# A change to a kernel

A Trainium2 kernel in raw Bass. Each change is traced through the code before it is run; then its result is given, and at the end why.

## The inputs

From the reference program:

~~~python
kernel_name = 'mk_xattn_ffn_d2_seqx_r8_82fae3'
~~~

The reference program's inputs, by name, type and shape:

~~~text
x: float32 [64, 128, 128]
ctx_1024: float32 [64, 120, 128]
L0_xattn_W: float32 [128, 128]
L0_xattn_b: float32 [128]
L0_ffn_gate_w: float32 [128, 8]
L0_ffn_sh_gate: float32 [128, 256]
L0_ffn_sh_up: float32 [128, 256]
L0_ffn_sh_down: float32 [256, 128]
L0_ffn_rt_gate: float32 [8, 128, 256]
L0_ffn_rt_up: float32 [8, 128, 256]
L0_ffn_rt_down: float32 [8, 256, 128]
L1_xattn_Wq: float32 [128, 128]
L1_xattn_bq: float32 [128]
L1_xattn_Wk: float32 [128, 128]
L1_xattn_bk: float32 [128]
L1_xattn_Wv: float32 [128, 128]
L1_xattn_bv: float32 [128]
L1_ffn_W_in: float32 [2040, 128]
L1_ffn_b_in: float32 [2040]
L1_ffn_W_out: float32 [128, 2040]
~~~

## The kernel

This version passes the check below. Parts that the changes do not touch are left out, as marked.

~~~python
from contextlib import ExitStack
import numpy as np
import concourse.bass as bass
from concourse import mybir
F32 = mybir.dt.float32
F32R = mybir.dt.float32r
BF16 = mybir.dt.bfloat16
I32 = mybir.dt.int32
ALU = mybir.AluOpType
ACT = mybir.ActivationFunctionType
AX = mybir.AxisListType
P = 128
B = 64
KEYS = 120
G = 4
NG = B // G
W = G * P
KW = G * KEYS
XB = 4
E = 8
FI = 256
FC = FI // P
HALVES = 2
HGS = (8, 8)
G0 = (0, 8)
HG = HGS[0]
# ... lines 27 to 29 left out
HRS = tuple(n // G for n in HTILES)
R0 = (0, HRS[0])
NR = sum(HRS)
HR = HRS[0]
MB, MT = HBS[0], HTILES[0]
QUADS = ((0, 4), (4, 3), (7, 1), (8, 4), (12, 4))
TREES = 8
# ... lines 37 to 55 left out
    before = np.triu(np.ones((P, P), np.float32), 1) - 1.0
# ... lines 57 to 70 left out
def program(nc, x, ctx_kv, ctx_t, w0, b0, gate, sh_gate, sh_up, sh_down, rt_gate, rt_up, rt_down,
# ... lines 72 to 74 left out
    rows2 = nc.dram_tensor("rows2", (B, P, P), F32, kind="Internal").ap()
    with ExitStack() as ctx:
        def sb(name, shape, dt=F32):
            return ctx.enter_context(nc.sbuf_tensor(name, shape, dt))
        def sem(name):
            return ctx.enter_context(nc.semaphore(name))
        def sems(name, n):
            return [sem(f"{name}{i}") for i in range(n)]
# ... lines 83 to 89 left out
        before = sb("before", [P, P], BF16)
# ... lines 91 to 113 left out
        SCORE = sb("SCORE", [P, B])
        POS = sb("POS", [P, B], I32)
        EXPERTS = sb("EXPERTS", [P, NR], I32)
# ... lines 117 to 126 left out
        TREE_W, EXPERT_W = 4 * 2 * TREES * P, E * 2 * FI + E * FC * P
        WORK = TREE_W + EXPERT_W
# ... lines 129 to 131 left out
        class Cut:
            def __init__(self, start, end):
                self.at, self.end = start, end
            def take(self, name, n, parts=P, dt=F32):
                size = n if dt != BF16 else n // 2
                t = nc.alloc_sbuf_tensor_at(name, [parts, n], dt, offset=arena_base + 4 * self.at)
                self.at += -(-size // 8) * 8
                assert self.at <= self.end, name
                return t[:, :]
            def two(self, name, n, parts=P, dt=F32):
                return [self.take(f"{name}{i}", n, parts, dt) for i in range(2)]
        def bank(i, n=512, parts=P):
            return PS[0:parts, 512 * i:512 * i + n]
        IDENT = WA[:, C_ID:C_ID + P]
        COUNTS_IN = ((bank(3, HBS[0] * E), bank(0, HBS[0] * E)),
                     (bank(7, HBS[1] * E), bank(7, 2 * HBS[1] * E)[:, HBS[1] * E:]))
        NODES = 2 * TREES * P
        cut = Cut(0, TREE_W // 2)
        win_f, wout_f = cut.take("win_f", NODES), cut.take("wout_f", NODES)
        cut = Cut(0, TREE_W // 2)
        win_l, wout_l = cut.take("win_l", NODES, dt=F32R), cut.take("wout_l", NODES, dt=F32R)
        cut = Cut(TREE_W // 2, TREE_W)
        win_h, wout_h = cut.take("win_h", NODES, dt=F32R), cut.take("wout_h", NODES, dt=F32R)
        cut = Cut(TREE_W // 2, TREE_W)
        SGU_h, SGU_l = (cut.take(n, 2 * FI, dt=F32R) for n in ("SGU_h", "SGU_l"))
# ... lines 157 to 162 stand in the diff
        cut = Cut(WORK, ARENA)
        xs += cut.two("xsb", W)
        scatter_end = cut.at
        ctx_rows = cut.two("ctx_rows", W, KEYS)
        ctxT = cut.two("ctxT", KW)
        xn = cut.take("xn", W)
        xnT = cut.take("xnT", W)
        K0T = cut.take("K0T", KW)
        prob = cut.take("prob", KW)
        probT = cut.take("probT", W, KEYS)
        xn2 = cut.take("xn2", W)
        LGT = cut.take("LGT", W)
        s_act = cut.take("s_act", FC * W)
        zeros = cut.take("zeros", P)
        lead = cut.take("lead", MB * E)
        onehot = cut.take("onehot", MB * E)
        slot = cut.take("slot", MB * E)
        counts = cut.take("counts", MB * E)
# ... lines 181 to 191 left out
        packed = cut.take("packed", HR)
        onehot_b = cut.take("onehot_b", MB * E, dt=BF16)
        cut = Cut(scatter_end, ARENA)
# ... lines 195 to 205 left out
        cut = Cut(WORK, scatter_end)
        x4T_h = cut.take("x4T_h", W, dt=F32R)
        x4T_l = cut.take("x4T_l", W, dt=F32R)
        cut = Cut(TREE_W, WORK)
# ... lines 210 to 212 left out
        cut = Cut(scatter_end, ARENA)
# ... lines 214 to 216 left out
        x_in, c_in, ct_in = sems("x_in", 2), sems("c_in", 2), sems("ct_in", 2)
        w_id, w_tree, w_exp = sem("w_id"), sem("w_tree"), sem("w_exp")
        w_att, w_late = sem("w_att"), sem("w_late")
        m_step, m_ps, m_done = sem("m_step"), sem("m_ps"), sem("m_done")
        w0_step, gate_step, gate_done = sem("w0_step"), sem("gate_step"), sem("gate_done")
        lg_step, a_vb = sem("lg_step"), sem("a_vb")
        cast_done, zero_done, zeroed, half_done, ones_done, tree_hi, tree_split = (
            sem(n) for n in ("cast_done", "zero_done", "zeroed", "half_done", "ones_done", "tree_hi", "tree_split"))
        (a_k0_ps, a_k0, a_k1_ps, a_k1, a_v_ps, a_v, a_st1, a_mv1, a_ve1, a_rs1, a_xn, a_xnT_ps, a_xnT,
         a_s_ps, a_max, a_exp, a_pT_ps, a_pT, a_pv_ps, a_rec, a_x1, a_st2, a_mv2, a_ve2, a_rs2, a_xn2, a_rows,
         a_x2T_ps, a_x2h, a_x2l, a_g_ps, a_gT, a_lgT_ps,
         a_lg) = (sem(n) for n in (
             "a_k0_ps", "a_k0", "a_k1_ps", "a_k1", "a_v_ps", "a_v", "a_st1", "a_mv1", "a_ve1", "a_rs1", "a_xn",
             "a_xnT_ps", "a_xnT", "a_s_ps", "a_max", "a_exp", "a_pT_ps", "a_pT", "a_pv_ps", "a_rec",
             "a_x1", "a_st2", "a_mv2", "a_ve2", "a_rs2", "a_xn2", "a_rows", "a_x2T_ps", "a_x2h", "a_x2l",
             "a_g_ps", "a_gT", "a_lgT_ps", "a_lg"))
        s_gu_ps, s_sil, s_act_d, s_y_ps, s_add, s_w_hi, s_w = (
            sem(n) for n in ("s_gu_ps", "s_sil", "s_act_d", "s_y_ps", "s_add", "s_w_hi", "s_w"))
# ... lines 235 to 241 stand in the diff
        y_in, stored = sems("y_in", 2), sems("stored", 2)
        (c_idx, c_x2, c_st3, c_mv3, c_ve3, c_rs3, c_xn3, c_xnT_ps, c_xnT, c_s_ps, c_max, c_shift, c_exp,
         c_sum, c_pT_ps, c_pT, c_pv_ps, c_rec, c_x3, c_st4, c_mv4, c_ve4, c_rs4, c_xn4, c_x4T_ps, c_x4h, c_x4l) = (
             sem(n) for n in (
                 "c_idx", "c_x2", "c_st3", "c_mv3", "c_ve3", "c_rs3", "c_xn3", "c_xnT_ps", "c_xnT",
                 "c_s_ps", "c_max", "c_shift", "c_exp", "c_sum", "c_pT_ps", "c_pT", "c_pv_ps", "c_rec", "c_x3", "c_st4",
                 "c_mv4", "c_ve4", "c_rs4", "c_xn4", "c_x4T_ps", "c_x4h", "c_x4l"))
        t_in, t_dec, t_mask, t_silu, t_hi, t_hi_dve, t_lo, t_out, t_acc, t_accT, t_res = (sem(n) for n in (
            "t_in", "t_dec", "t_mask", "t_silu", "t_hi", "t_hi_dve", "t_lo", "t_out", "t_acc", "t_accT", "t_res"))
        block = ctx.enter_context(nc.Block())
        def cols(a, start, n):
            return a[:, start:start + n] if isinstance(start, int) else a[:, bass.ds(start, n)]
        def tile(a, j, n=P):
            return a[:, j * n:(j + 1) * n]
        def by_tile(a, n=P):
            return a.rearrange("p (t n) -> p t n", n=n)
        def slots(tensors, r, h, n=G):
# ... lines 259 to 264 stand in the diff
        def experts_of(eng, r):
            word = eng.value_load(cols(EXPERTS, r, 1)[0:1, :], min_val=0, max_val=E ** G - 1)
            return [(word // E ** t) % E for t in range(G)]
        def first(g):
            return isinstance(g, int) and g == 0
        def below(g, n):
# ... lines 271 to 278 stand in the diff
            return 2 + pair_tiles(r, 1)
        DVE_TREE = 1
        ROUTES = {HG - 1: "choose0", HG + 1: "choose1", HG + 2: "choose2", HG + 3: "count", NG + 1: "pack", NG + 2: "all"}
        SCATTER_FROM = HG + 4
        CALLS = [0, 6, 12, 18, 24, 30, 32]
        def phase_a(body):
            def stage(n):
                return n if 0 <= n < NG else None
            for f in range(NG + 3):
                k = f - SCATTER_FROM
                body(stage(f), stage(f - 1), stage(f - 2), stage(f - 3), f % 2,
                     range(CALLS[k], CALLS[k + 1]) if 0 <= k < len(CALLS) - 1 else (), ROUTES.get(f))
        def turned_by_act(g):
            return HG + 1 <= g <= HG + 3
        def quad_of(m):
            return [q for q, (start, n) in enumerate(QUADS) if start <= m < start + n][0]
        def ends_quad(m):
            return m is not None and m + 1 in [start + n for start, n in QUADS]
        def half_of(q):
            return 0 if QUADS[q][0] < HG else 1
        V_POOL = HG + 4
        FIRST_EARLY = HR + 2
        def c_bank(h, n, b):
            return 7 if below(h, n) else b
        def phase_c(eng, body):
            body(0, 0, None)
            with eng.Fori(0, NG // 2 - 2) as i:
                body(2 * i + 1, 1, i)
                body(2 * i + 2, 0, i)
            for g in range(NG - 3, NG):
# ... lines 309 to 314 left out
        LATE_W = [(SGU[:, 0:FI], sh_gate), (SGU[:, FI:], sh_up),
                  (by_tile(SD[:, :]), sh_down.rearrange("(c i) h -> i c h", c=FC)), (GATE[:, :], gate),
                  (WA[:, C_IN:], const[:, C_IN:C_RANK]), (c_rout[:, :], const[:, C_RANK:C_END]), (b_in_c[:, :], b_in)]
        @block.sync
        def _(sp):
            for u in range(2):
                sp.sem_inc(r_out[u], 16)
                sp.sem_inc(stored[u], 16)
            def load_group(g, u):
                sp.dma_start(by_tile(cols(X, g * W, W)),
                             x[bass.ds(g * G, G), :, :].rearrange("b s d -> s b d")).then_inc(x_in[u], 16)
                sp.dma_start(by_tile(ctxT[u], KEYS),
                             ctx_t[bass.ds(g * G, G), :, :].rearrange("b d s -> d b s")).then_inc(ct_in[u], 16)
            def load_context(g, u):
                sp.dma_start(by_tile(ctx_rows[u]),
                             ctx_kv[bass.ds(g * G, G), :, :].rearrange("b s d -> s b d")).then_inc(c_in[u], 16)
            load_group(0, 0)
            sp.wait_ge(w_att, 16 * len(ATT_W))
# ... lines 333 to 335 left out
            for dst, src in LATE_W:
                sp.dma_start(dst, src).then_inc(w_late, 16)
            sp.wait_ge(a_k1_ps, 1)
            load_group(2, 0)
            gate_up = WGU.rearrange("p (e n) -> p e n", e=E)
            def zero_slots(h, start):
                n = HTILES[h] // 2
                sp.dma_start(x_sorted[h][start * P:(start + n) * P, :].rearrange("(t p) d -> p t d", p=P),
                             zeros.unsqueeze(1).to_broadcast([P, n, P])).then_inc(zeroed, 16)
            def load_later(g):
                if g == 4:
                    zero_slots(0, 0)
                if g == 5:
                    zero_slots(0, HTILES[0] // 2)
                if g == 6:
                    zero_slots(1, 0)
                if g == 7:
                    zero_slots(1, HTILES[1] // 2)
                if g == 8:
                    sp.dma_start(win_f, w_in).then_inc(w_tree, 16)
                if g == 9:
                    sp.dma_start(by_tile(wout_f), w_out.rearrange("(c i) h -> i c h", c=2 * TREES)).then_inc(w_tree, 16)
                if g == 10:
                    sp.dma_start(gate_up[:, :, 0:FI], rt_gate.rearrange("e h i -> h e i")).then_inc(w_exp, 16)
                if g == 11:
                    sp.dma_start(gate_up[:, :, FI:], rt_up.rearrange("e h i -> h e i")).then_inc(w_exp, 16)
                if g == 12:
# ... lines 363 to 372 stand in the diff
                    sp.wait_ge(a_pv_ps, g + 1)
                    load_context(g + 2, g % 2)
                if g < NG - 3:
                    sp.wait_ge(a_k1_ps, g + 2)
                    load_group(g + 3, (g + 1) % 2)
                sp.wait_ge(a_xn2, g + 1)
                sp.dma_start(rows2[g * G:(g + 1) * G, :, :].rearrange("b s d -> s b d"),
                             by_tile(xn2)).then_inc(a_rows, 16)
            sp.wait_ge(zero_done, 1)
            for g in range(NG):
                if g == HG:
                    for k in range(XB):
                        load_rows(k)
                if g == HG + 4:
                    load_rows(4)
                if g == HG + 5:
                    load_rows(5)
                    load_rows(6)
                if g == HG + 6:
                    load_rows(7)
                if g == HG + 7:
                    load_rows(8)
                    load_rows(9)
                load_later(g)
                a_body(g)
            def r_load(r, u, h):
                sp.dma_start(by_tile(xs_in[u]),
                             slots(x_sorted, r, h)).then_inc(r_in[u], 16)
            def r_next(r, u, h):
                sp.wait_ge(r_xT_ps, r + 1)
                r_load(r + 2, u, h)
            all_scattered(sp, HG)
# ... lines 405 to 416 stand in the diff
                    r_next(2 * i + u, u, 1)
            with sp.Fori(0, NG // 2) as i:
                for u in range(2):
                    sp.wait_ge(t_res, 2 * i + u + 1)
                    sp.dma_start(out[bass.ds((2 * i + u) * G, G), :, :].rearrange("b s d -> s b d"),
                                 by_tile(res[u])).then_inc(stored[u], 16)
            for u in range(2):
                sp.wait_ge(stored[u], 16 * (NG // 2 + 1))
            sp.wait_ge(a_rows, 16 * NG)
            sp.wait_ge(zeroed, 16 * 4)
        @block.gpsimd
        def _(pool):
            pool.memset(neg_half[:, :], -0.5).then_inc(half_done, 1)
            pool.memset(eps[:, :], EPS).then_inc(half_done, 1)
            pool.memset(zeros, 0.0).then_inc(zero_done, 1)
            pool.memset(all_ones[:, :], 1.0).then_inc(ones_done, 1)
            pool.wait_ge(half_done, 2)
            def rstd(s, g, mv_done, ve_done, rs_done):
                pool.wait_ge(mv_done, g + 1)
                pool.tensor_tensor(ve[:, s, :], mv[:, s, :, 1], eps[:, :], ALU.add).then_inc(ve_done, 1)
                pool.wait_ge(ve_done, g + 1)
                pool.tensor_tensor(rs[:, s, :], ve[:, s, :], neg_half[:, :], ALU.pow).then_inc(rs_done, 1)
            def scale(k):
                v = k % XB
                pool.wait_ge(k_in[v], 16 * (k // XB + 1))
                pool.tensor_tensor(by_tile(xs[v]), by_tile(xs[v]),
# ... lines 443 to 455 stand in the diff
                if calls and calls[0] == 0:
                    pool.wait_ge(zeroed, 16 * 4)
                    pool.wait_ge(scored, 1)
                    scale(0)
                    pool.wait_ge(placed, 1)
                half = (len(calls) + 1) // 2
                for t in calls[:half]:
                    scatter(t, 0, HG)
                if g is not None and g < V_POOL:
                    pool.wait_ge(a_v, g + 1)
                    row = by_tile(cols(V, g * W, W))
                    pool.tensor_tensor(row, row, bvr[:, :].unsqueeze(1).to_broadcast([KEYS, G, P]),
                                       ALU.add).then_inc(a_vb, 1)
                if g is not None:
                    rstd(1, g, a_mv2, a_ve2, a_rs2)
                for t in calls[half:]:
# ... lines 472 to 481 stand in the diff
                pool.sem_inc(pool_passed, 1)
                for j in range(G):
                    pool.indirect_dma_start(tile(ys[u], j), None, y_sorted[half],
                                            bass.IndirectOffsetOnAxis(ap=idx[:, u, j:j + 1], axis=0)
                                            ).then_inc(y_in[u], 16)
            all_scattered(pool, NG)
            for u in range(2):
                pool.wait_ge(r_out[u], 16 * (len(range(u, HR, 2)) + 1))
            gather(0, 0, 0)
            gather(1, 1, 0)
            rstd(0, 0, c_mv3, c_ve3, c_rs3)
            gather(2, 0, 0)
            rstd(1, 0, c_mv4, c_ve4, c_rs4)
            rstd(0, 1, c_mv3, c_ve3, c_rs3)
            for u in range(2):
                pool.wait_ge(r_out[u], 16 * (NR // 2 + 1))
            def c_body(g, u, half):
                if not last(g, 2):
                    rstd(0, g + 2, c_mv3, c_ve3, c_rs3)
                    if not last(g, 3):
                        gather(g + 3, 1 - u, half)
                if not last(g, 1):
                    rstd(1, g + 1, c_mv4, c_ve4, c_rs4)
            c_body(0, 0, 0)
            with pool.Fori(0, HG // 2 - 2) as i:
                c_body(2 * i + 1, 1, 0)
                c_body(2 * i + 2, 0, 0)
            with pool.Fori(HG // 2 - 2, NG // 2 - 2) as i:
                c_body(2 * i + 1, 1, 1)
                c_body(2 * i + 2, 0, 1)
            for g in range(NG - 3, NG):
                c_body(g, g % 2, 1)
        @block.scalar
        def _(act):
# ... lines 516 to 521 stand in the diff
            def score(h):
                act.wait_ge(top_done, (3, 5)[h])
                act.activation(SCORE[:, B0[h]:B0[h] + HBS[h]], top[:, 0:HBS[h]], ACT.Sigmoid).then_inc(scored, 1)
            def evac_keys(f):
                act.wait_ge(a_k1_ps, f + 1)
                if first(f):
                    act.wait_ge(m_done, 1)
                act.activation(cols(KT, f * KW, KW), bank(0, KW), ACT.Identity, bias=bmc[:, :]).then_inc(a_k1, 1)
            def a_body(f, g, l, m, u, calls=(), route=None):
                if m is not None:
                    q = quad_of(m)
                    at = (m - QUADS[q][0]) * 32
                    act.wait_ge(a_g_ps, m + 1)
                    if q and at == 0:
                        act.wait_ge(a_lgT_ps, q)
                    act.activation(LGT[at:at + 32, :], bank(2, W, 32), ACT.Copy).then_inc(a_gT, 1)
                if g is not None:
                    act.wait_ge(a_max, g + 1)
                    if not first(g):
# ... lines 541 to 546 left out
                if first(g):
                    evac_keys(0)
                if l is not None:
                    act.wait_ge(a_x2T_ps, l + 1)
                    if not first(l):
                        act.wait_ge(a_g_ps, l)
                    act.activation(xn2T_h, bank(2), ACT.Copy).then_inc(a_x2h, 1)
                if f is not None:
# ... lines 555 to 559 left out
                    if route == "count":
                        act.wait_ge(r_cnt, 1)
                        act.activation(et(counts), by_tile(COUNTS_IN[0][1], E).rearrange("p t e -> p e t"), ACT.Copy)
                        act.activation(ahead, COUNTS_IN[0][0], ACT.Copy).then_inc(r_read, 1)
                    act.wait_ge(a_xnT_ps, f + 1)
                    act.activation(xnT, bank(2), ACT.Identity, bias=1.0).then_inc(a_xnT, 1)
                if l is not None:
                    act.wait_ge(s_gu_ps, l + 1)
                    if not first(l):
# ... lines 569 to 573 left out
                if f is not None and not first(f):
# ... lines 575 to 581 left out
            def c_xnT_evac(h):
                act.wait_ge(c_xnT_ps, h + 1)
                if not first(h):
                    act.wait_ge(c_s_ps, h)
                act.activation(xn3T, bank(c_bank(h, 2, 5)), ACT.Identity, bias=1.0).then_inc(c_xnT, 1)
            def c_softmax(h):
                act.wait_ge(c_shift, h + 1)
                act.activation(prob1, prob1, ACT.Exp, scale=SCALE).then_inc(c_exp, 1)
            def c_pT_evac(h):
                act.wait_ge(c_pT_ps, h + 1)
                if not first(h):
                    act.wait_ge(c_pv_ps, h)
                act.activation(prob1T, bank(c_bank(h, 1, 5), W, KEYS), ACT.Copy).then_inc(c_pT, 1)
            def c_x4_high(h):
                act.wait_ge(c_x4T_ps, h + 1)
                act.activation(x4T_h, bank(7), ACT.Copy).then_inc(c_x4h, 1)
            def r_silu(r, v):
                n = pair_tiles(r, v)
                act.wait_ge(r_gu_ps, 2 * r + v + 1)
                pair = by_tile(PS[:, 512 * (1 + 2 * v):512 * (1 + 2 * v + n)], 512)
                act.activation(by_tile(sg[v][:, 0:n * FI], FI), pair[:, :, 0:FI], ACT.Silu).then_inc(r_sg, 1)
            def r_evac_y(r, u, stores, h):
                act.wait_ge(r_y_ps, 2 * r + 2)
                act.wait_ge(r_out[u], 16 * (stores + 1))
                n = unit_tiles(r)
                act.activation(yo[u][:, 0:n * P], bank(6, n * P), ACT.Copy).then_inc(r_y, 1)
                act.wait_ge(r_y, r + 1)
                act.dma_start(slots(y_sorted, r, h, n),
# ... lines 610 to 635 stand in the diff
                q = TREES * g + p
                if not below(q, 2):
                    act.wait_ge(t_lo, 2 * q - 2)
                for c in range(2):
                    act.wait_ge(t_mask, 2 * q + c + 1)
                    act.activation(tile(sil[p % 2], c, W), bank(2 * (p % 2) + c), ACT.Silu,
                                   bias=b_in_c[:, 2 * p + c:2 * p + c + 1]).then_inc(t_silu, 1)
                if p == DVE_TREE:
                    return
                if not below(q, 2):
                    act.wait_ge(t_out, 2 * q - 2)
                for c in range(2):
                    act.wait_ge(t_silu, 2 * q + c + 1)
                    act.activation(tile(sil_h[p % 2], c, W), tile(sil[p % 2], c, W), ACT.Copy).then_inc(t_hi, 1)
            def t_acc_evac(g):
                act.wait_ge(t_out, 2 * TREES * (g + 1))
                if not first(g):
                    act.wait_ge(t_acc, g)
                act.activation(accT, bank(4), ACT.Copy).then_inc(t_accT, 1)
            def c_body(g, u, stores):
                for p in range(TREES):
# ... lines 657 to 659 left out
                    if p == 0 and not first(g):
                        t_acc_evac(g - 1)
                    if not last(g, 1):
                        if p == 1:
                            c_softmax(g + 1)
                        if p == 3:
                            c_pT_evac(g + 1)
                    if not last(g, 2):
                        if p == 5:
                            c_xnT_evac(g + 2)
            phase_c(act, c_body)
            t_acc_evac(NG - 1)
        @block.tensor
        def _(pe):
            def turn(dst, src, rows, n, signal):
                for j in range(G):
                    i = pe.transpose(dst[0:n, j * rows:(j + 1) * rows], tile(src, j, n), IDENT[0:rows, 0:rows])
                i.then_inc(signal, 1)
            def r_turn(r, u):
                pe.wait_ge(r_in[u], 16 * (r // 2 + 1))
                turn(bank(0), xs_in[u], P, P, r_xT_ps)
# ... lines 681 to 696 left out
            def a_count(h):
                if h == 0:
                    pe.wait_ge(cast_done, 1)
                    pe.wait_ge(ones_done, 1)
                    pe.wait_ge(s_add, HG + 1)
# ... lines 702 to 709 left out
            def project_keys(f, u):
                pe.wait_ge(ct_in[u], 16 * (f // 2 + 1))
                if first(f):
# ... lines 713 to 716 left out
            def a_body(f, g, l, m, u, calls=(), route=None):
                if g is not None:
                    pe.wait_ge(a_xnT, g + 1)
                    pe.wait_ge(a_k0, g + 1)
                    if not first(g):
# ... lines 722 to 726 left out
                if first(g):
# ... lines 728 to 730 left out
                elif f is not None:
                    project_keys(f, u)
                if route == "all":
                    pe.wait_ge(a_gT, NG)
                    turn(bank(5), LGT, P, P, a_lgT_ps)
                if m is not None:
                    pe.wait_ge(s_act_d, m + 1)
                    pe.wait_ge(a_v, min(m + 3, NG))
                    s_down(0)
                if l is not None:
                    pe.wait_ge(a_xn2, l + 1)
                    pe.wait_ge(a_xnT, min(l + 2, NG))
                    if not first(l):
                        pe.wait_ge(a_gT, l)
                    turn(bank(2), xn2, P, P, a_x2T_ps)
                if m is not None:
                    s_down(2).then_inc(s_y_ps, 1)
                if route == "all":
                    pe.wait_ge(a_k1, NG)
                    r_turn(0, 0)
                    a_count(1)
                    pe.wait_ge(w_exp, 48)
                    pe.wait_ge(routed, 1)
# ... lines 754 to 759 stand in the diff
                if first(g):
                    project_keys(f, u)
                if l is not None:
                    if first(l):
                        pe.wait_ge(s_w, 1)
                    pe.wait_ge(a_x2h, l + 1)
                    for n in range(2 * FC):
                        w = slice(n * P, (n + 1) * P)
                        pe.matmul(bank(4 + n), SGU_l[:, w], xn2T_h, start=True, stop=False)
                        pe.matmul(bank(4 + n), SGU_h[:, w], xn2T_h, start=False, stop=False)
                if g is not None:
                    pe.wait_ge(c_in[1 - u], 16 * (g // 2 + 1))
                    pe.wait_ge(a_pT, g + 1)
                    for j in range(G):
                        i = pe.matmul(tile(bank(1), j), tile(probT, j), tile(ctx_rows[1 - u], j),
                                      start=True, stop=True)
                    i.then_inc(a_pv_ps, 1)
                if route == "count":
                    pe.wait_ge(a_k0, f + 1)
                    a_count(0)
                if f is not None:
                    pe.wait_ge(a_xn, f + 1)
                    if first(f):
# ... lines 783 to 798 left out
                if f is not None:
# ... lines 800 to 803 left out
                    if first(f):
# ... lines 805 to 809 left out
                if f is not None and not first(f):
# ... lines 811 to 814 left out
                if l is not None:
                    if first(l):
                        pe.wait_ge(gate_done, 1)
                    pe.wait_ge(a_xnT, f + 1 if f is not None else NG)
                    pe.matmul(bank(2), GATE_hl, xn2T_h, start=True, stop=False)
                    pe.matmul(bank(2), GATE_hl, xn2T_l, start=False, stop=True).then_inc(a_g_ps, 1)
# ... lines 821 to 836 left out
            def c_values(h):
                pe.wait_ge(c_pT, h + 1)
                if first(h):
                    pe.wait_ge(a_vb, V_POOL)
                if not below(h, 2):
                    pe.wait_ge(t_res, h - 1)
                for j in range(G):
                    i = pe.matmul(tile(bank(c_bank(h, 1, 6)), j), tile(prob1T, j), cols(V, h * W + j * P, P),
                                  start=True, stop=True)
                i.then_inc(c_pv_ps, 1)
            def c_turn_x4(h):
                pe.wait_ge(c_xn4, h + 1)
                turn(bank(7), xn_c, P, P, c_x4T_ps)
            pe.wait_ge(s_add, NG)
            pe.wait_ge(a_rows, 16 * NG)
            def r_down(r, v, experts):
                pe.wait_ge(r_act, 2 * r + v + 1)
                for t in range(pair_tiles(r, v)):
                    for c in range(FC):
                        i = pe.matmul(tile(bank(6), 2 * v + t), tile(ract[v], FC * t + c),
                                      cols(WD, experts[2 * v + t] * (FC * P) + c * P, P), start=(c == 0), stop=(c == FC - 1))
                i.then_inc(r_y_ps, 1)
            def r_body(r, u, was, now=None, end=False):
# ... lines 860 to 870 stand in the diff
                    if r == FIRST_EARLY + 3:
                        c_scores(0)
                    if r == FIRST_EARLY + 5:
                        c_values(0)
                    if r == FIRST_EARLY + 7:
                        c_turn_x4(0)
                if not first(r):
                    pe.wait_ge(r_y, r)
                r_down(r, 0, now)
                if end:
                    return now
                r_gate_up(q + 3, 1, r + 1, 1 - u)
                return now, coming
            r_gate_up(1, 1, 0, 0)
            r_body(0, 0, None, first_experts)
            with pe.Fori(0, HR // 2 - 1) as i:
                now, coming = r_body(2 * i + 1, 1, experts_of(pe, 2 * i))
                r_body(2 * i + 2, 0, now, coming)
            pe.wait_ge(routed, 2)
            now, coming = experts_of(pe, HR - 2), None
            for r in range(HR - 1, NR - 1):
                now, coming = r_body(r, r % 2, now, coming)
                if r == FIRST_EARLY + 2:
                    c_turn_x(0)
                if r == FIRST_EARLY + 4:
                    c_turn_prob(0)
            now = r_body(NR - 1, 1, now, coming, end=True)
            r_down(NR - 1, 1, now)
# ... lines 899 to 918 left out
            def t_output(g, p):
                q = TREES * g + p
                if p == 0 and not first(g):
                    pe.wait_ge(t_accT, g)
                for c in range(2):
                    pe.wait_ge(t_lo, 2 * q + c + 1)
                    hi, lo = tile(wout_h, 2 * p + c), tile(wout_l, 2 * p + c)
# ... lines 926 to 930 left out
            def c_body(g, u, stores):
                for p in range(TREES):
                    if p == 3 and not first(g):
# ... lines 934 to 936 left out
                    if p + 1 < TREES:
                        t_logits(g, p + 1)
                    if p == 7 and not last(g, 1):
                        c_turn_x4(g + 1)
                    t_path(g, p)
                    if not last(g, 1):
                        if p == 0:
                            c_scores(g + 1)
                        if p == 3:
                            c_turn_prob(g + 1)
                        if p == 4:
                            c_values(g + 1)
                    if not last(g, 2):
                        if p == 5:
                            c_turn_x(g + 2)
                    if p:
                        t_output(g, p - 1)
                    elif not first(g):
# ... lines 955 to 963 stand in the diff
            turn(bank(6), accT, P, P, t_acc)
        @block.vector
        def _(dve):
            def stats(s, g, st_done, mv_done):
                dve.sem_inc(dve_passed, 1)
                for j in range(G):
                    i = dve.bn_stats(st[:, s, j, :], cols(X, g * W + j * P, P))
                i.then_inc(st_done, 1)
                dve.wait_ge(st_done, g + 1)
                dve.sem_inc(dve_passed, 1)
                for j in range(G):
                    i = dve.bn_aggr(mv[:, s, j, :], st[:, s, j, :])
                i.then_inc(mv_done, 1)
            def normalise(s, g, rs_done, dst, done):
                dve.wait_ge(rs_done, g + 1)
                for j in range(G):
                    i = dve.tensor_scalar(tile(dst, j), cols(X, g * W + j * P, P), mv[:, s, j, 0:1],
# ... lines 981 to 987 left out
            def split_trees_high():
                dve.wait_ge(w_tree, 32)
                dve.tensor_copy(win_h, win_f)
                dve.tensor_copy(wout_h, wout_f).then_inc(tree_hi, 1)
            def split_trees_low(lo, f32, hi):
                dve.wait_ge(tree_hi, 1)
                dve.tensor_tensor(lo, f32, hi.bitcast(F32), ALU.subtract).then_inc(tree_split, 1)
# ... lines 995 to 1042 left out
            def a_body(f, g, l, m, u, calls=(), route=None):
                if g is not None:
                    dve.wait_ge(a_s_ps, g + 1)
                    dve.tensor_reduce(nmax[:, :], by_tile(bank(1, KW), KEYS), AX.X, ALU.max,
                                      negate=True).then_inc(a_max, 1)
                if first(g):
                    take_merged()
                if l is not None:
                    if not first(l):
# ... lines 1052 to 1076 left out
                if first(f):
                    centre(w_id, w0_step, 1, W0, b0c, b0d, W0C)
                if f is not None:
                    if not first(f):
                        dve.wait_ge(a_xnT_ps, f)
                    normalise(0, f, a_rs1, xn, a_xn)
                if first(f):
# ... lines 1084 to 1096 left out
                if f is not None and f >= V_POOL:
                    dve.wait_ge(a_v_ps, f + 1)
                    dve.tensor_tensor(by_tile(cols(V, f * W, W)), by_tile(bank(3, W, KEYS)),
# ... lines 1100 to 1116 left out
                if first(g):
# ... lines 1118 to 1133 left out
            def a_choose(q):
# ... lines 1135 to 1150 left out
                if QUADS[q][0] + QUADS[q][1] in (HG, NG):
# ... lines 1152 to 1175 left out
            def a_pack(h):
# ... lines 1177 to 1183 left out
                step(dve.tensor_reduce(packed[:, 0:HRS[h]], by_tile(ex, G), AX.X, ALU.add))
# ... lines 1185 to 1193 left out
            def c_norm3(h):
                if not first(h):
                    dve.wait_ge(c_x4T_ps, 1 if below(h, 2) else h - 1)
                normalise(0, h, c_rs3, xn_c, c_xn3)
            def c_max_scores(h):
                dve.wait_ge(c_s_ps, h + 1)
                dve.tensor_reduce(nmax[:, :], by_tile(bank(7, KW), KEYS), AX.X, ALU.max, negate=True).then_inc(c_max, 1)
                dve.wait_ge(c_max, h + 1)
                if not first(h):
                    dve.wait_ge(c_pT_ps, h)
                dve.tensor_tensor(by_tile(prob1, KEYS), by_tile(bank(7, KW), KEYS),
                                  nmax[:, :].unsqueeze(2).to_broadcast([P, G, KEYS]), ALU.add).then_inc(c_shift, 1)
            def c_attended(h):
                dve.wait_ge(c_exp, h + 1)
                dve.tensor_reduce(ssum[:, :], by_tile(prob1, KEYS), AX.X, ALU.add).then_inc(c_sum, 1)
# ... lines 1209 to 1220 left out
            def c_norm4(h):
                dve.wait_ge(c_xnT_ps, 1 if first(h) else NG if last(h, 1) else h + 2)
# ... lines 1223 to 1226 left out
            def r_mul(r, v):
# ... lines 1228 to 1231 left out
                pair = by_tile(PS[:, 512 * (1 + 2 * v):512 * (1 + 2 * v + n)], 512)
                dve.tensor_tensor(by_tile(ract[v][:, 0:n * FI], FI), by_tile(sg[v][:, 0:n * FI], FI), pair[:, :, FI:],
                                  ALU.mult).then_inc(r_act, 1)
            def c_rows3(h):
                c_add_routed(h, h)
                c_stats3(h)
# ... lines 1238 to 1244 left out
                return coming
            def r_second(r, coming):
                r_weights(r + 1, 1, coming)
                r_mul(r, 1)
            a_first_slots(1)
            coming = r_first(0)
            a_slots(1)
            r_second(0, coming)
            a_pack(1)
            dve.wait_ge(routed, 2)
            with dve.Fori(1, HR - 2) as r:
                coming = r_first(r)
                r_second(r, coming)
            for r in range(HR - 2, NR - 1):
                coming = r_first(r)
                if r == FIRST_EARLY + 1:
                    c_rows3(0)
                if r == FIRST_EARLY + 2:
# ... lines 1263 to 1285 stand in the diff
                if not below(q, 2):
                    dve.wait_ge(t_mask, 2 * q - 2)
                dve.tensor_scalar(dec[p % 2], bank(2 * (p % 2)), b_in_c[:, 2 * p:2 * p + 1], 0.0,
                                  ALU.add, ALU.is_gt).then_inc(t_dec, 1)
            def t_low(g, p):
                q = TREES * g + p
                if p == DVE_TREE:
                    if not first(g):
                        dve.wait_ge(t_out, 2 * q - 2)
                    for c in range(2):
                        dve.wait_ge(t_silu, 2 * q + c + 1)
                        dve.tensor_copy(tile(sil_h[p % 2], c, W), tile(sil[p % 2], c, W)).then_inc(t_hi_dve, 1)
                for c in range(2):
                    if p == DVE_TREE:
                        dve.wait_ge(t_hi_dve, 2 * g + c + 1)
                    else:
                        dve.wait_ge(t_hi, 2 * ((TREES - 1) * g + p - (p > DVE_TREE)) + c + 1)
                    dve.tensor_tensor(tile(sil_l[p % 2], c, W), tile(sil[p % 2], c, W),
                                      tile(sil_h[p % 2], c, W).bitcast(F32), ALU.subtract).then_inc(t_lo, 1)
            def t_result(g, u, stores):
                dve.wait_ge(t_acc, g + 1)
                dve.wait_ge(stored[u], 16 * (stores + 1))
                dve.tensor_tensor(res[u], cols(X, g * W, W), bank(6), ALU.add).then_inc(t_res, 1)
            def c_body(g, u, stores):
                for p in range(TREES):
                    if p:
                        t_low(g, p - 1)
                    elif not first(g):
# ... lines 1314 to 1316 left out
                    elif not last(g, 1):
                        c_x4_low(g + 1)
                        t_decide(g + 1, 0)
                    if p == 3 and not first(g):
                        t_result(g - 1, 1 - u, stores)
# ... lines 1322 to 1330 left out
                    if not last(g, 2):
# ... lines 1332 to 1335 left out
                        if p == 3:
                            c_norm3(g + 2)
            t_decide(0, 0)
            phase_c(dve, c_body)
            t_low(NG - 1, TREES - 1)
            t_result(NG - 1, 1, NG // 2 - 1)
# ... lines 1342 to 1372 left out
~~~

## The check

Each version is built for the chip and then run in the instruction-level simulator with its race detector on. The run must end, and the outputs must be finite and agree with the reference within bounds. A version can fail by a data race, a semaphore race, a deadlock, NaN or inf, wrong values, a read of memory that it has not written, or a refusal by the build. The simulator fills memory that was never written with NaN and refuses most reads of bytes that still belong to an earlier tile.

## Change 1, to the kernel above

~~~diff
--- before.py
+++ after.py
@@ -157,6 +157,8 @@
         xn2T_h, xn2T_l = (cut.take(n, W, dt=F32R) for n in ("xn2T_h", "xn2T_l"))
         GATE_hl = cut.take("GATE_hl", P, dt=F32R)
         xs = cut.two("xsa", W)
+        cut = Cut(TREE_W // 2, TREE_W)
+        late_rows = [cut.take(f"late_rows{i}", W) for i in range(XB)]
         cut = Cut(TREE_W, WORK)
         WGU = cut.take("WGU", E * 2 * FI)
         WD = cut.take("WD", E * FC * P)
@@ -235,7 +237,7 @@
         top_done, route_step, r_oh, r_cnt, r_read, scored, placed, routed, dve_passed, pool_passed = (
             sem(n) for n in ("top_done", "route_step", "r_oh", "r_cnt", "r_read", "scored", "placed", "routed",
                              "dve_passed", "pool_passed"))
-        k_scaled, k_in, scattered = sem("k_scaled"), sems("k_in", XB), sems("scattered", XB)
+        k_scaled, k_late, k_in, scattered = sem("k_scaled"), sem("k_late"), sems("k_in", XB), sems("scattered", XB)
         r_in, r_out = sems("r_in", 2), sems("r_out", 2)
         r_xT_ps, r_xT, r_w, r_gu_ps, r_sg, r_act, r_y_ps, r_y = (sem(n) for n in (
             "r_xT_ps", "r_xT", "r_w", "r_gu_ps", "r_sg", "r_act", "r_y_ps", "r_y"))
@@ -259,6 +261,8 @@
             return tensors[h][bass.ds((r - R0[h]) * W, n * P), :].rearrange("(t p) d -> p t d", p=P)
         def et(a):
             return a.rearrange("p (e t) -> p e t", e=E)
+        def rows_of(k):
+            return late_rows[k - HG - XB] if k >= HG + XB else xs[k % XB]
         def all_scattered(eng, units):
             for v in range(XB):
                 eng.wait_ge(scattered[v], 16 * G * len(range(v, units, XB)))
@@ -271,8 +275,8 @@
             return isinstance(g, int) and g < n
         def last(g, n):
             return isinstance(g, int) and g >= NG - n
-        def last_unit(r):
-            return isinstance(r, int) and r == NR - 1
+        def near_end(r):
+            return isinstance(r, int) and r >= NR - 2
         def pair_tiles(r, v):
             return 1 if v and isinstance(r, int) and r in (HR - 1, NR - 1) else 2
         def unit_tiles(r):
@@ -363,10 +367,12 @@
                     sp.dma_start(by_tile(WD), rt_down.rearrange("e (c i) h -> i (e c) h", c=FC)).then_inc(w_exp, 16)
             def load_rows(k):
                 v, i = k % XB, k // XB
-                if i:
+                if k >= HG + XB:
+                    sp.wait_ge(a_g_ps, NG)
+                elif i:
                     sp.wait_ge(scattered[v], 16 * G * i)
                 sp.wait_ge(a_rows, 16 * (k + 1))
-                sp.dma_start(by_tile(xs[v]), rows2[k * G:(k + 1) * G, :, :].rearrange("b s d -> s b d")
+                sp.dma_start(by_tile(rows_of(k)), rows2[k * G:(k + 1) * G, :, :].rearrange("b s d -> s b d")
                              ).then_inc(k_in[v], 16)
             def a_body(g):
                 if g < NG - 2:
@@ -405,12 +411,10 @@
             sp.wait_ge(a_pv_ps, NG)
             r_load(0, 0, 0)
             r_load(1, 1, 0)
-            for k in range(HG + 2, HG + XB):
+            for k in range(HG + 2, NG):
                 load_rows(k)
             for r in range(HR - 2):
                 r_next(r, r % 2, 0)
-                if r > 2 and HG + XB + r - 3 < NG:
-                    load_rows(HG + XB + r - 3)
             all_scattered(sp, NG)
             with sp.Fori(HR // 2 - 1, NR // 2 - 1) as i:
                 for u in range(2):
@@ -443,13 +447,17 @@
                                    SCORE[:, k * G:(k + 1) * G].unsqueeze(2).to_broadcast([P, G, P]),
                                    ALU.mult).then_inc(k_scaled, 1)
             def scatter(t, h, end):
-                v = (t // G) % XB
-                if t % G == 2 and t // G + 1 < end:
-                    scale(t // G + 1)
-                pool.wait_ge(k_scaled, t // G + 1)
+                k = t // G
+                v = k % XB
+                if t % G == 2 and k + 1 < end:
+                    scale(k + 1)
+                if k < HG + XB:
+                    pool.wait_ge(k_scaled, k + 1)
+                else:
+                    pool.wait_ge(k_late, k - HG - XB + 1)
                 pool.sem_inc(pool_passed, 1)
                 pool.indirect_dma_start(x_sorted[h], bass.IndirectOffsetOnAxis(ap=POS[:, t:t + 1], axis=0),
-                                        tile(xs[v], t % G), None).then_inc(scattered[v], 16)
+                                        tile(rows_of(k), t % G), None).then_inc(scattered[v], 16)
             def a_body(f, g, l, m, u, calls=(), route=None):
                 if f is not None:
                     rstd(0, f, a_mv1, a_ve1, a_rs1)
@@ -472,10 +480,11 @@
                     scatter(t, 0, HG)
             phase_a(a_body)
             pool.wait_ge(scored, 2)
-            scale(HG)
+            for k in range(HG, HG + XB):
+                scale(k)
             pool.wait_ge(placed, 2)
             for t in range(B0[1], B):
-                scatter(t, 1, NG)
+                scatter(t, 1, HG)
             def gather(h, u, half):
                 pool.tensor_copy(idx[:, u, :], cols(POS, h * G, G)).then_inc(c_idx, 1)
                 pool.wait_ge(c_idx, h + 1)
@@ -516,6 +525,13 @@
             for weights, done in ((FIRST_W, w_id), (ATT_W, w_att)):
                 for dst, src in weights:
                     act.dma_start(dst, src).then_inc(done, 16)
+            def scale(k):
+                act.wait_ge(k_in[k % XB], 16 * (k // XB + 1))
+                rows = rows_of(k)
+                for j in range(G):
+                    i = act.activation(tile(rows, j), tile(rows, j), ACT.Identity,
+                                       scale=SCORE[:, k * G + j:k * G + j + 1])
+                i.then_inc(k_late, 1)
             def r_evac_x(r, u):
                 act.wait_ge(r_xT_ps, r + 1)
                 act.activation(xsT[u], bank(0), ACT.Copy).then_inc(r_xT, 1)
@@ -610,26 +626,23 @@
                               by_tile(yo[u][:, 0:n * P])).then_inc(r_out[u], 16)
             def r_body(r, u, stores):
                 r_silu(r, 0)
-                if not last_unit(r):
+                if r < NR - 1:
                     r_evac_x(r + 1, 1 - u)
-                if isinstance(r, int):
-                    if r == FIRST_EARLY + 3:
-                        c_xnT_evac(0)
-                    if r == FIRST_EARLY + 4:
-                        c_softmax(0)
-                    if r == FIRST_EARLY + 5:
-                        c_pT_evac(0)
-                r_silu(r, 1)
-                if not first(r):
-                    r_evac_y(r - 1, 1 - u, stores, 1 if isinstance(r, int) and r > HR else 0)
-            r_body(0, 0, None)
-            with act.Fori(0, HR // 2 - 1) as i:
-                r_body(2 * i + 1, 1, i)
-                r_body(2 * i + 2, 0, i)
-            for r in range(HR - 1, NR):
-                r_body(r, r % 2, (r - 1) // 2)
+                if 1 <= r <= XB:
+                    scale(HG + XB + r - 1)
+                if r == FIRST_EARLY + 3:
+                    c_xnT_evac(0)
+                if r == FIRST_EARLY + 4:
+                    c_softmax(0)
+                if r == FIRST_EARLY + 5:
+                    c_pT_evac(0)
                 if r == FIRST_EARLY + 7:
                     c_x4_high(0)
+                r_silu(r, 1)
+                if r:
+                    r_evac_y(r - 1, 1 - u, stores, 1 if r > HR else 0)
+            for r in range(NR):
+                r_body(r, r % 2, (r - 1) // 2)
             r_evac_y(NR - 1, 1, NR // 2 - 1, 1)
             c_xnT_evac(1)
             def t_silu_high(g, p):
@@ -754,6 +767,7 @@
                     first_experts.extend(experts_of(pe, 0))
                     pe.wait_ge(a_x1, NG)
                     r_gate_up(0, 0, 0, 0)
+                    r_turn(1, 1)
                 if g is not None:
                     pe.wait_ge(a_exp, g + 1)
                     turn(bank(1, W, KEYS), prob, P, KEYS, a_pT_ps)
@@ -860,11 +874,12 @@
                 q = 2 * r
                 if not end:
                     coming = experts_of(pe, r + 1)
-                    r_turn(r + 1, 1 - u)
                 if not first(r):
                     r_down(r - 1, 1, was)
                 if not end:
                     r_gate_up(q + 2, 0, r + 1, 1 - u)
+                    if not near_end(r):
+                        r_turn(r + 2, u)
                 if now is None:
                     now = experts_of(pe, r)
                 if isinstance(r, int):
@@ -955,9 +970,9 @@
                         t_output(g - 1, TREES - 1)
                     if p == TREES - 1 and not last(g, 1):
                         t_logits(g + 1, 0)
-            pe.wait_ge(r_y, NR)
             pe.wait_ge(tree_split, 2)
             t_logits(0, 0)
+            pe.wait_ge(r_y, NR)
             phase_c(pe, c_body)
             t_output(NG - 1, TREES - 1)
             pe.wait_ge(t_accT, NG)
@@ -1263,23 +1278,23 @@
                     c_norm3(0)
                 if r == FIRST_EARLY + 6:
                     c_norm4(0)
-                    c_rows3(1)
                 r_second(r, coming)
                 if r == HR + 1:
                     split_trees_high()
-                if r == FIRST_EARLY + 1:
+                if r == FIRST_EARLY:
                     split_trees_low(win_l, win_f, win_h)
+                if r == FIRST_EARLY + 2:
+                    split_trees_low(wout_l, wout_f, wout_h)
                 if r == FIRST_EARLY + 3:
                     c_max_scores(0)
                 if r == FIRST_EARLY + 4:
-                    split_trees_low(wout_l, wout_f, wout_h)
+                    c_rows3(1)
                 if r == FIRST_EARLY + 5:
                     c_rows4(0)
-                if r == FIRST_EARLY + 6:
-                    c_norm3(1)
             r_mul(NR - 1, 0)
             r_mul(NR - 1, 1)
             c_x4_low(0)
+            c_norm3(1)
             def t_decide(g, p):
                 q = TREES * g + p
                 dve.wait_ge(t_in, q + 1)
~~~

### Trace

**Step 1. Hunks in order.**
- `late_rows`: four fp32 [128, 512] buffers from `TREE_W // 2`.
- `k_late`: a new semaphore. `k_in` keeps XB = 4 members.
- `rows_of(k)`: late buffers for k >= 12, else `xs[k % 4]`.
- `near_end(r)` replaces `last_unit`.
- `load_rows`: k >= 12 waits `a_g_ps` at NG instead of `scattered[v]`, loads `rows_of(k)`, still increments `k_in[v]`.
- SP: units 10..15 load in one run; the staggered loads in the `r_next` loop go.
- Pool `scatter`: `k_late` for k >= 12; `scale` there runs only for 8..11.
- ScalarE: a new `scale` for 12..15 at r = 1..4, and an unrolled `r_body`.
- PE: `r_turn(1, 1)` in phase A; `r_turn(r + 2, u)` after `r_gate_up`; `r_y` wait placed after `t_logits(0, 0)`.
- DVE: `split_trees_low`, `c_rows3(1)` and `c_norm3(1)` move.

**Step 2. Do the bytes of `late_rows` overlap live data?** TREE_W = 4·2·8·128 = 8192 words, so the cut starts at 4096. In that half `SGU_h` and `SGU_l` take 1024 words and `xn2T_h`, `xn2T_l` take 1024. `GATE_hl` (128) and `xsa` (1024) follow, if line 157 continues the same cut, as printed. `late_rows` takes 4·512 = 2048 words, so it covers SGU and xn2T only. The last readers are the shared gate/up matmuls and the two `GATE_hl` matmuls, the second of which carries `a_g_ps`. PE matmuls complete in order, so `sp.wait_ge(a_g_ps, NG)` closes the write-after-read. `win_h` is written over the bytes later, by `split_trees_high` at r = HR + 1. Unit HR's data requires `all_scattered(sp, NG)`, so the scatters have read `late_rows` by then.

**Step 3. Is the ScalarE scale legal and fed?** It is an Identity activation with a [128, 1] fp32 scale from `SCORE`, SBUF to SBUF in place. The Trainium skill's ScalarE page allows a pointer operand as the scale. `score(1)` writes `SCORE` on the same engine; its call line is left out, but Pool's `scored, 2` shows it precedes phase A's end. `i.then_inc(k_late, 1)` sits on the last of four in-order activations, and Pool waits `k - 11` for each k. This is sound.

**Step 4. What does `k_in[v]` count now?** The loads per v are k = v, v+4, v+8, v+12, each adding 16. The waits are `16 * (k // XB + 1)`: 48 for k = 8..11 on Pool, 64 for k = 12..15 on ScalarE. The old `load_rows(12)` waited `scattered[0] >= 16*4*3 = 192`, meaning that unit 8 had been scattered, hence scaled, hence its wait on 48 already passed. So only one load per `k_in[v]` was in flight. The new line replaces that with `a_g_ps`. Does anything else order load k + 4 after load k?

SP by hand: `load_rows(8)` and `load_rows(9)` are issued at g = 15. Then come `a_body(15)`, `all_scattered(sp, HG)` (units 0..7), `a_pv_ps`, two `r_load`s, and the loop k = 10..15.
- k = 10: waits `scattered[2] >= 128` (units 2 and 6, already met by `all_scattered`), then `a_rows`; issues, incrementing `k_in[2]`.
- k = 11: the same with v = 3.
- k = 12: waits `a_g_ps`, `a_rows >= 208`; issues, `k_in[0]`.
- k = 13: issues, `k_in[1]`.
- k = 14: issues, incrementing `k_in[2]`.
- k = 15: issues, incrementing `k_in[3]`.

Between k = 10 and k = 14 no line waits for `k_in[2]` or for a scatter of unit 10. `a_g_ps` comes from PE and does not depend on these loads. Pool's `scale(10)` waits `k_in[2] >= 48`. The count before is 32, and the sixteen increments of load 10 and the sixteen of load 14 can mix to reach 48. The DMA page of the Trainium skill warns of exactly this: two DMAs in flight sharing a semaphore let the wait pass before the earlier one has landed, and completion is not FIFO per issuing engine.

**Step 5. Could another order save it?** For k = 8 against 12, Pool's `scale(8)` comes after `scored, 2`, and nothing it signals is waited on by SP before load 12. `all_scattered(sp, HG)` covers only units 0..7. For 10 against 14 the two issues are nearly adjacent on every schedule. The rest of the kernel keeps one load per semaphore in flight (`x_in`, `c_in`, `r_in` doubled, `k_in` of XB members), or waits for a total (`w_exp, 48`). The suspicion stands: a wait on 48 that different increments can meet, with `scale(10)` possibly touching `xs[2]` early.

**Step 6. `scattered[v]`.** Unit 12's scatters may overlap unit 8's on `scattered[0]`. The waits left on it are totals: `all_scattered(·, NG)` at 256. The wait on 128 for k = 10 precedes unit 10's scatters. No mixing there.

**Step 7. PE turns.** `r_turn(1, 1)` writes bank 0 after `r_gate_up(0, ...)`, which consumes `xsT[0]`; its wait on `r_xT` is in left-out lines. In the loop, `r_turn(r + 2, u)` follows the gate/up of r + 1, which needs `r_evac_x(r + 1)`, so bank 0 is read out on the same condition. The r = HR - 2 trip turns unit HR inside the Fori. That waits for `all_scattered`, hence for ScalarE scales at r = 1..4 and Pool scatters, none of which need PE at r = HR - 2. SP's `r_next(HR - 2)` needs `r_xT_ps >= HR - 1`, already given by an earlier turn. `near_end` stops at r = NR - 2, so the last turn is NR - 1. No cycle appears.

**Step 8. The tail.** `t_logits(0, 0)` before `r_y`: it reuses low banks; `r_down(NR - 1, 0)` waited `r_act`, so silu and multiply have read the first pair's banks. Bank 6 is still guarded by the later `r_y` wait. `c_x4_high(0)` before `r_evac_y(18)` needs `c_turn_x4(0)`, which PE issues before its own `r_y` wait at that r. `c_rows3(1)` at FIRST_EARLY + 4 follows `c_norm3(0)`, which has read the statistics.

**Step 9. Weighing.** Buffers, operands and progress hold. The fault expected first is `k_in[v]`: with the `scattered` wait dropped, loads k and k + 4 are in flight on one semaphore, and Pool's wait at 48 can be met by the later load's increments. The detector should report a semaphore race; a data race on `xs` is the consequence and ranks second.

Verdict before the run: it fails with a semaphore race (chance of passing: 14 in 100).

### Result

The version failed with a semaphore race.

~~~text
SemaphoreRace: Pool (I-744) waits for semaphore $181 k_in2 >= 48, which can be met by SP (I-298) (incremented it to 48) and also by SP (I-310) (incremented it to 64): on hardware the wait may pass after either.
~~~

## Trying a fix

Step 4 found this: I-298 is load 10, reaching 48 on `k_in2`; I-310 is load 14, reaching 64; Pool's I-744 is the wait in `scale(10)`. SP must see 48 before issuing load 14, and likewise for the other late pairs.

~~~diff
--- before.py
+++ after.py
@@ -370,4 +370,5 @@
                 if k >= HG + XB:
                     sp.wait_ge(a_g_ps, NG)
+                    sp.wait_ge(k_in[v], 16 * i)
                 elif i:
                     sp.wait_ge(scattered[v], 16 * G * i)
~~~

For units 12 to 15, `i` is 3, so SP holds each load until its `k_in[v]` is at 48; the increments to 64 then follow those that Pool counted. Loads 8 to 11 are issued earlier, so the wait cannot deadlock, and no semaphore or buffer is added. The late buffers and ScalarE scaling remain. The main risk is a second fault in the moved PE turns or the tail. Chance of passing: 77 in 100.

The patched version passed the check.

The pass confirms that the waits for 48 before loads 12 to 15 cure the semaphore race; the patched version was not run on a chip. It gives up the overlap of loads 12 to 15 with loads 8 to 11 on the same `k_in[v]`; late buffers and ScalarE scaling stay. "SP must see 48" is too strong: separate semaphores for the late loads would also do. Moved PE and DVE lines had no run of their own.

## Why change 1 failed

A wait for a count is safe from a later increment if that increment is ordered after the wait, or after the increments that the wait counted. The Trainium skill's DMA page gives the hardware side: with two DMAs in flight on one semaphore, the wait can pass before the first has landed.

Before the change, load 14 waited for `scattered[2]` at 192, hence for unit 10's scatters and the wait before them. The patch orders it after load 10's increments.

On a chip, `scale(10)` could multiply stale rows in `xs[2]` and give wrong values (not run).

The trace in hindsight. The verdict before the run was right, and step 4 decided it.

Two side claims are false. Step 1: "`scale` there runs only for 8..11"; inside `scatter` it runs for units 1 to 7 (`k + 1 < end`, with `end` at HG = 8), and 8 to 11 are scaled in the new loop before the wait on `placed`. Step 6: "The waits left on it are totals"; `load_rows` also waits for 64 for k = 4 to 7 and for 128 for k = 8 to 11, and `all_scattered(sp, HG)` waits for 128.

Two more claims go beyond the printed lines. Step 3: Pool's wait for `scored, 2` does not show that `score(1)` precedes the end of phase A on ScalarE; it shows only that Pool needs that signal. Step 5: "nearly adjacent on every schedule" is too strong, since SP waits for `a_g_ps` at NG between loads 11 and 12 and no printed line orders that signal before load 10; the race needs that nothing orders load 14 after load 10's increments, not that the two issues are adjacent.

Step 8's "`r_evac_y(18)`" guesses HR = 10; `HTILES` is left out. Steps 2, 3, 7 and 8 lean partly on left-out lines. The patched version's pass settles their doubts for the simulator.

To carry over. When a change drops a wait that stood before a DMA, check whether that wait also kept an earlier DMA on the same completion semaphore from being in flight. If a consumer waits for an intermediate count, give the later DMA its own semaphore, or order its increments after that wait or after the increments that the wait counts.
